# A change to a kernel

A Trainium2 kernel in raw Bass. Each change is traced through the code before it is run; then its result is given, and at the end why.

## The inputs

From the reference program:

~~~python
kernel_name = 'mk_seq_postln_d1_jaxref_r8_14a54f'
~~~

The reference program's inputs, by name, type and shape:

~~~text
L0_attn_hidden_states: float32 [2, 512, 512]
L0_attn_Wq: float32 [512, 4096]
L0_attn_Wk: float32 [512, 1024]
L0_attn_Wv: float32 [512, 1024]
L0_attn_Wo: float32 [4096, 512]
L0_ffn_W_base: float32 [512, 512]
L0_ffn_b_base: float32 [512]
L0_ffn_W_router: float32 [8, 512]
L0_ffn_b_router: float32 [8]
L0_ffn_lora_A: float32 [8, 512, 16]
L0_ffn_lora_B: float32 [8, 16, 512]
~~~

## The kernel

This version passes the check below. Parts that the changes do not touch are left out, as marked.

~~~python
import numpy as np
import concourse.bass as bass
from concourse import mybir
from contextlib import ExitStack
G, B, NI, HG, C = 8, 2, 4, 4, 4
NU, NT = G * B, G * B * NI
SCALE = 128.0 ** -0.5
EPS = 1e-5
NV = 16
TWO15 = 32768.0
DOWN = 2.0 ** -24
BIG = 3.0e38
def v_tile(u, i):
    p, r = divmod(u, 4)
    if u == 0:
        return 0, 4 + i
    if i not in (1, 2):
        return None
    if r == 0:
        return p, 5 + i
    return (p + 1, 2 * r - 3 + i) if p < 3 else None
def v_slot(p, tt):
    return (8 * p + tt) % NV
def new_values(n):
    return [(n + 1) // 2] if n % 2 and (n + 1) // 2 < G // 2 else []
def fetches(u, i):
    g, b = divmod(u, B)
    n = g + 2
    if b and n < G:
        if i == 1:
            return [("wq", n, h) for h in range(HG)] + [("wk", n)] + [("wo", n, h) for h in range(HG)] + [("wv", p, k) for p in new_values(n) for k in range(2)]
    if u == 0 and i == 0:
        return [("wo", 1, h) for h in range(HG)] + [("wv", p, k) for p in new_values(1) for k in range(2)]
    if u == NU - 2:
        return {0: [("lb",), ("wra",)], 1: [("wb", c) for c in range(C)]}.get(i, [])
    return []
def splits(u, i):
    g, b = divmod(u, B)
    n = g + 1
    if n < G:
        if b:
            return {0: [("wo", n, 2), ("wo", n, 3)]}.get(i, [])
        more = [("wv", p, k) for p in new_values(n) for k in range(2)]
        return {1: [("wq", n, 0), ("wk", n)], 2: [("wq", n, h) for h in (1, 2, 3)],
                3: more + [("wo", n, 0), ("wo", n, 1)]}.get(i, [])
    if u == NU - 2:
        return {0: [("lb",)], 1: [("wra",)], 2: [("wb", 0), ("wb", 1)], 3: [("wb", 2), ("wb", 3)]}[i]
    return []
def projections(u, i):
    steps = {0: [("Q", u + 1, 1), ("Q", u + 1, 2)][u == 0:], 1: [("Q", u + 1, 3)], 2: [("Q", u + 2, 0)], 3: [("K", u + 2)]}[i]
    return [x for x in steps if x[1] < NU]
WORK = {"PV": 3, "W": 3, "Q": 12, "K": 12, "Vp": 6, "F": 3}
def shares(others, n):
    total = sum(WORK.get(x[0], 0) for x in others)
    runs, at = [[] for _ in range(n)], 0
    for x in others:
        w = WORK.get(x[0], 0)
        runs[min(n - 1, int(n * (at + w / 2) / total))].append(x)
        at += w
    return runs
def ahead(t, runs):
    for h in range(HG):
        yield ("S", t, h)
# ... lines 64 to 76 left out
def with_maxima(t, runs):
    u, i = divmod(t, NI)
    g, b = divmod(u, B)
    n = 1 if u == 0 else g + 2
    if u == 0 and i == 0:
        runs[3] += [("most", "o", 1), ("most", "v", 1)]
    elif b and n < G and i == 2:
        runs[1] += [("most", "q", n)]
        runs[3] += [("most", "k", n)] + [("most", "v", p) for p in new_values(n)]
    elif b and n < G and i == 3:
        runs[2] += [("most", "o", n)]
    return runs
def reads(name, key):
    if name == "S":
        return [("K_lo", key[0] // NI), ("Q_lo", key[0] // NI, key[1])]
    if name == "PV":
        u = key[0] // NI
        return [("Vp_lo", u // B // 2, 4 * (u % B) + key[1])]
    return [("O_lo", key[0])] if name == "W" else []
# ... lines 96 to 99 left out
        yield from (x for x in held if x in needed)
# ... lines 101 to 105 left out
        elif name in ("K", "Q", "Vp"):
# ... lines 107 to 112 left out
def plan():
    for piece in (("wk", 0), ("x", 0, 0), ("x", 0, 1), ("x", 0, 2), ("x", 0, 3), ("wq", 0, 0), ("wq", 0, 1), ("wq", 0, 2),
                  ("wq", 0, 3), ("x", 1, 0), ("x", 1, 1), ("x", 1, 2), ("x", 1, 3), ("wv", 0, 0), ("wv", 0, 1), ("wo", 0, 0),
                  ("wo", 0, 1), ("wo", 0, 2), ("wo", 0, 3)):
        yield ("fetch", *piece)
    yield ("consts",)
    yield ("rows",)
    yield ("most", "k", 0)
    yield ("most", "x0", 0)
    yield ("most", "x0", 1)
    yield ("most", "x0", 2)
    yield ("warm",)
    yield ("turn", "A")
    yield ("factor", "A")
    yield ("most", "q", 0)
    yield ("turn", "B")
    yield ("wk", 0)
    yield ("x", 0, 0)
    yield ("factor", "B")
# ... lines 132 to 135 left out
    yield ("wq", 0, 1)
    yield ("K", 0)
    yield ("wq", 0, 2)
    yield ("most", "x1", 0)
    yield ("Q", 0, 0)
    yield ("most", "v", 0)
    yield ("wq", 0, 3)
    yield ("Q", 0, 1)
    yield ("turn", "C")
    yield ("S", 0, 0)
    yield ("S", 0, 1)
    yield ("factor", "C")
# ... lines 148 to 168 left out
    yield ("norm", 0, 1)
    yield ("Q", 1, 0)
    yield ("rest", 0, 1)
    yield ("turn", "D")
    for h in range(HG):
        yield ("fetch", "wq", 1, h)
    yield ("fetch", "wk", 1)
    runs = shares([("Vp", 0, 2), ("factor", "D"), ("wo", 0, 0), ("K", 1), ("wo", 0, 1), ("Q", 1, 1), ("wo", 0, 2), ("Vp", 0, 3),
                   ("wo", 0, 3)], 6)
# ... lines 178 to 180 left out
    for t in range(NT):
        u, i = divmod(t, NI)
        g, b = divmod(u, B)
        late = u == NU - 1
        fill = [("W", t - 1, h) for h in range(HG)] if t else []
        fill[0 if i == 1 else len(fill):0 if i == 1 else len(fill)] = projections(u, i)
        if b == 0 and g + 1 < G and i == (g == 0):
            fill[2:2] = [("turn", g + 1)]
            fill[6:6] = [("factor", g + 1)]
        if v_tile(u, i):
            fill += [("Vp", *v_tile(u, i))]
        if u and (i != 1 or u == NU - 2):
            fill[3:3] = splits(u, i)
        pv = [("PV", t, j) for j in range(i + 1)]
        for piece in fetches(u, i):
# ... lines 196 to 274 left out
    yield ("st2", 7)
    yield ("fin", 7)
PIECES = ("wk", "x", "wq", "wv", "wo", "wra", "wb", "lb")
NSC = 6 + 4 * (G - 1)
def column(kind, n):
    if kind == "x":
        return 3 * n
    if n == 0:
        return {"k": 1, "q": 2, "v": 4, "o": 5}[kind]
    return 6 + 4 * (2 * n - 2) + 3 if kind == "v" else 6 + 4 * (n - 1) + "qko".index(kind)
def stage_groups(stage):
    if stage in ("A", "B", "C", "D"):
        return {"A": [("x", 0, 3), ("k", 0, 1)], "B": [("q", 0, 1)], "C": [("x", 1, 1), ("v", 0, 1)], "D": [("o", 0, 1)]}[stage]
    return [(kind, stage, 1) for kind in "qko"] + [("v", p, 1) for p in new_values(stage)]
def maximum_column(kind, n, m=0):
    if kind == "x0":
        return NSC + m
    return column("x", 1) if kind == "x1" else column(kind, n)
def on_dve(name, key):
    if name == "wk":
        return key == (0,)
    if name == "x":
        return key[0] == 0 or key[1] % 2 == 1
    if name == "wq":
        return key in ((0, 0), (0, 2))
    if name == "wv":
        return key == (0, 1)
    return name == "wo" and key[0] == 0 and key[1] % 2 == 0
def on_act_queue(piece):
    return piece in (("x", 0, 1), ("x", 0, 3), ("wq", 0, 1), ("wq", 0, 3))
def raw_slot(name, *key):
    if name == "x":
        return 11 + 4 * key[0] + key[1]
    return {"wq": 0, "wk": 4, "wo": 5, "wv": 9, "lb": 4, "wra": 9, "wb": 0}[name] + (key[-1] if name in ("wq", "wo", "wv", "wb") else 0)
class Seen:
    def __init__(self, engine):
        self.engine, self.most = engine, {}
    def wait_ge(self, sem, n):
        if self.most.get(sem.name, 0) < n:
            self.engine.wait_ge(sem, n)
            self.most[sem.name] = n
def post_ln_block(nc, xT_d, x_d, wq_d, wk_d, wv_d, wo_d, wb_d, wra_d, lb_d, bb_d, br_d, out_d):
    f32, f32r, f16, i32 = mybir.dt.float32, mybir.dt.float32r, mybir.dt.float16, mybir.dt.int32
    ALU, ACT = mybir.AluOpType, mybir.ActivationFunctionType
    ctx = ExitStack()
    with ctx:
        def sb(name, shape, dt=f32):
            return ctx.enter_context(nc.sbuf_tensor(name, shape, dt))
# ... lines 323 to 326 left out
        kT = sb("kT", [128, 2, 2, 512], f16)
        qT = sb("qT", [128, 2, 2, HG, 512], f16)
        v16 = sb("v16", [128, 2, NV, 256], f16)
        rowmax = sb("rowmax", [128, NSC + 3])
        allmax = sb("allmax", [128, NSC])
        bound = sb("bound", [128, NSC])
        power = sb("power", [128, NSC])
        scale_of = sb("scale_of", [128, NSC])
        xpower2 = sb("xpower2", [128, 2])
        xpower = sb("xpower", [128, 2])
        back_of = sb("back_of", [128, G, 4])
        warm = sb("warm", [128, 1])
# ... lines 339 to 342 left out
        y = sb("y", [128, 8, 512])
        mask = sb("mask", [128, 512])
        ident = sb("ident", [128, 128])
        mx = sb("mx", [128, 8])
        rs = sb("rs", [128, 8])
        ri = sb("ri", [128, 2, 8])
        bb = sb("bb", [128, 512])
        br = sb("br", [128, 8])
        ik = sb("ik", [128, 8])
        ones8 = sb("ones8", [128, 8])
        mhalf = sb("mhalf", [128, 1])
# ... lines 354 to 359 left out
        bank = [ctx.enter_context(nc.psum_tensor(f"bank{n}", [128, 512], f32)) for n in range(8)]
# ... lines 361 to 366 left out
        with ExitStack() as early:
            wq = early.enter_context(nc.sbuf_tensor("wq", [128, 2, 2, HG, 512], f16))
            wv = early.enter_context(nc.sbuf_tensor("wv", [128, 2, 1024], f16))
# ... lines 370 to 375 left out
        signals = {
            "K": ["K"], "K_hi": ["kT_hi"], "K_lo": ["kT_lo"], "Q": ["Q"], "Q_hi": ["qT_hi"], "Q_lo": ["qT_lo"],
            "Vp": ["Vp"], "Vp_hi": ["v_hi"], "Vp_lo": ["v_lo"], "O_hi": ["oT_hi"], "O_lo": ["oT_lo"],
            "turn": ["turn"], "factor": ["allmax", "bound", "power", "scales"], "exp": ["exp"], "warm": ["table"],
            "st1": ["st1_bn", "st1_mv", "st1_var", "st1"], "ln1": ["ln1"], "zt": ["zt", "zT_hi", "zT_lo", "zb"],
            "R": ["R"], "base": ["base"],
            "sp": ["ra_half", "ra", "sp0", "sp1", "sp2", "sp3", "sp4", "hw"],
            "ht": ["ht", "hwT_hi", "hwT_lo"],
            "consts": ["mask0", "ident0", "mask", "ident", "mhalf", "ones8", "ik"],
        }
        number, sems, unit = {}, {}, {}
        def count(kind, *key, by=1):
            if kind not in sems:
                sems[kind], number[kind], unit[kind] = ctx.enter_context(nc.semaphore(f"s_{kind}")), {}, by
            number[kind][key] = len(number[kind]) + 1
        def done(kind, *key):
            return sems[kind], number[kind][key] * unit[kind]
        pieces, before, taken = {}, {}, {}
        for name, *key in order:
            if name == "factor":
                if key[0] != "A":
                    count("backs", *key)
                for kind, n, m in stage_groups(*key):
                    if kind == "x":
                        count("xpower", n)
            if name == "fetch":
# ... lines 402 to 409 left out
                    count("scaled", name, *key)
            elif name == "most":
                count("most", *key)
            elif name == "S":
                count("S", *key)
                count("max", *key)
            elif name == "inv":
# ... lines 417 to 453 left out
        def piece_done(name, *key):
            return done("lo_dve" if on_dve(name, key) else "lo_pool", name, *key)
        free = {"S": [(n, None) for n in (0, 1, 2)], "A": [(n, None) for n in (3, 4, 5, 6, 7)]}
        place, freed = {}, {}
        def take(kind, *step):
            place[step], freed[step] = free[kind].pop(0)
        def give(kind, step, *event):
            free[kind].append((place[step], event))
        for step in order:
# ... lines 463 to 473 left out
            elif name == "turn":
                take("S", *step)
            elif name == "factor":
                give("S", ("turn", *key), "allmax", *key)
            elif name == "PV":
                if key[1] == 0:
                    take("A", "PV", key[0])
# ... lines 481 to 517 left out
        def halves(name, key):
            if name == "x":
                return [xT[:, s, key[1], key[0] * 512:(key[0] + 1) * 512] for s in range(2)]
            if name == "wk":
                return [wk[:, key[0] % 2, s, :] for s in range(2)]
            if name == "wq":
                return [wq[:, key[0] % 2, s, key[1], :] for s in range(2)]
            if name == "wv":
                return [wv[:, s, key[1] * 512:(key[1] + 1) * 512] for s in range(2)]
            if name == "wo":
                return [wo[:, key[0] % 2, s, key[1], :] for s in range(2)]
            return wra if name == "wra" else wb[key[0]] if name == "wb" else lb
        def scale_for(name, key):
            if name in ("wra", "wb", "lb"):
                return None
            kind, n = name[-1], key[0]
            stage = {"x": ("A", "C")[n % 2], "k": "A", "q": "B", "v": "C", "o": "D"}[kind]
            if kind != "x" and n:
                stage = 2 * n - 1 if kind == "v" else n
            c = column(kind, n)
            return scale_of[:, c:c + 1], stage
        def raw_of(name, key, blocks=False):
            at = raw_slot(name, *key)
            r = extra[:, at - 11, :] if at > 10 else raw[:, 512 * at:512 * at + (544 if name == "wra" else 512)]
            parts = {"wk": C, "wq": C, "wv": 2, "wra": C}.get(name)
            return r.rearrange("p (c n) -> p c n", c=parts) if parts and blocks else r
        def halves_of_probs(t, h):
            w = 128 * (t % NI + 1)
            both = p16[:, h // 2, 0:4 * w].rearrange("p (s h n) -> p s h n", s=2, h=2)
            return both[:, 0, h % 2, :], both[:, 1, h % 2, :]
        def turned_of(t, j, s):
            w = 128 * (t % NI + 1)
            two = 2 * (t % 2)
            x = pT16[:, two:two + 2, 0:4 * w].rearrange("p a (s h n) -> p a s h n", s=2, h=2)
            return x[:, :, s, :, j * 128:(j + 1) * 128]
        def most_pieces(kind, n):
            if kind == "x0":
                return [("x", 0, c) for c in ((0, 1), (2,), (3,))[n]]
            if kind == "x1":
                return [("x", 1, c) for c in range(C)]
            if kind == "k":
                return [("wk", n)]
            return [("w" + kind, n, h) for h in range(2 if kind == "v" else HG)]
        def most_input(kind, n):
            at, to = (raw_slot(*most_pieces(kind, n)[m]) for m in (0, -1))
            return extra[:, at - 11:to - 10, :].rearrange("p a n -> p (a n)") if at > 10 else raw[:, 512 * at:512 * (to + 1)]
        def score_scale(t):
            u = t // NI
            return back_of[:, u // B, u % B:u % B + 1]
        def scales_back(g, x):
            return done("backs", g if g else "BCD"[x])
        def psum(*step):
            return bank[place[step]]
        block = ctx.enter_context(nc.Block())
        @block.sync
        def _(eng):
            sp_ = Seen(eng)
            for name, *key in order:
                key = tuple(key)
                if name == "fetch":
                    if not on_act_queue(key):
                        for piece in before[key]:
                            sp_.wait_ge(*piece_done(*piece))
                        eng.dma_start(raw_of(key[0], key[1:], True), source(key[0], key[1:])).then_inc(sems[f"raw{pieces[key]}"], 16)
                elif name == "rows":
                    eng.dma_start(bb[:, :], bb_d.rearrange("(a n) -> a n", a=1).to_broadcast([128, 512])).then_inc(sems["bb"], 16)
                    eng.dma_start(br[:, :], br_d.rearrange("(a n) -> a n", a=1).to_broadcast([128, 8])).then_inc(sems["br"], 16)
                    eng.dma_start(y[:, :, :], x_d.rearrange("(k p) n -> p k n", p=128)).then_inc(sems["rows"], 16)
                elif name == "rest":
# ... lines 587 to 595 left out
                    eng.dma_start_transpose(
                        pT16[:, 2 * (t % 2) + q, 0:cols].rearrange("p (c n) -> p c n", n=128),
                        p16[:, q, 0:cols]).then_inc(sems[f"turned{q}"], 16)
                elif name == "fin":
                    k, = key
# ... lines 601 to 604 left out
        def _(eng):
            pool = Seen(eng)
            for name, *key in order:
                key = tuple(key)
                if name == "consts":
                    eng.memset(mask[:, :], 0.0).then_inc(sems["mask0"], 1)
                    eng.memset(ident[:, :], 0.0).then_inc(sems["ident0"], 1)
                    pool.wait_ge(*done("mask0"))
                    eng.affine_select(out=mask[:, 384:512], in_=mask[:, 384:512], compare_op=ALU.is_ge, fill=-BIG,
                                      base=0, pattern=[[-1, 128]], channel_multiplier=1).then_inc(sems["mask"], 1)
                    pool.wait_ge(*done("ident0"))
                    eng.affine_select(out=ident[:, :], in_=ident[:, :], compare_op=ALU.not_equal, fill=1.0,
                                      base=0, pattern=[[-1, 128]], channel_multiplier=1).then_inc(sems["ident"], 1)
                    eng.memset(mhalf[:, :], -0.5).then_inc(sems["mhalf"], 1)
                    eng.memset(ones8[:, :], 1.0).then_inc(sems["ones8"], 1)
                    for m in range(8):
                        made = eng.memset(ik[:, m:m + 1], 1.0 / (m + 1))
                    made.then_inc(sems["ik"], 1)
                elif name in PIECES and not on_dve(name, key):
                    hi, lo = halves(name, key)
                    scale = scale_for(name, key)
                    pool.wait_ge(*done("hi", name, *key))
                    if scale:
                        pool.wait_ge(*done("scales", scale[1]))
                        eng.tensor_scalar(raw_of(name, key), raw_of(name, key), scale[0], None,
                                          ALU.mult).then_inc(sems["scaled"], 1)
                        pool.wait_ge(*done("scaled", name, *key))
                    eng.tensor_tensor(out=lo, in0=raw_of(name, key), in1=hi if scale else hi.bitcast(f32),
                                      op=ALU.subtract).then_inc(sems["lo_pool"], 1)
                elif name == "st1":
                    k, = key
                    n = k % 4
                    pool.wait_ge(*done("st1_mv", k))
                    eng.tensor_scalar(vs[:, n:n + 1], mv[:, n, 1:2], EPS, None, ALU.add).then_inc(sems["st1_var"], 1)
                    pool.wait_ge(*done("st1_var", k))
                    pool.wait_ge(*done("mhalf"))
                    eng.tensor_tensor(out=rstd[:, n:n + 1], in0=vs[:, n:n + 1], in1=mhalf[:, :],
                                      op=ALU.pow).then_inc(sems["st1"], 1)
                elif name == "zt":
                    k, = key
                    pool.wait_ge(*done("bb"))
                    pool.wait_ge(*done("zt", k))
                    eng.tensor_tensor(out=y[:, k, :], in0=y[:, k, :], in1=bb[:, :], op=ALU.add).then_inc(sems["zb"], 1)
                elif name == "st2" or name == "F" and key[0] < 5:
                    k, = key
                    n = k % 4
                    pool.wait_ge(*done("st2_mv", k))
                    eng.tensor_scalar(vs[:, 4 + n:5 + n], mv[:, 4 + n, 1:2], EPS, None, ALU.add).then_inc(sems["st2_var"], 1)
                    pool.wait_ge(*done("st2_var", k))
                    eng.tensor_tensor(out=rstd[:, 4 + n:5 + n], in0=vs[:, 4 + n:5 + n], in1=mhalf[:, :],
                                      op=ALU.pow).then_inc(sems["st2"], 1)
# ... lines 656 to 689 left out
                    eng.activation(warm[:, :], mhalf[:, :], ACT.Exp).then_inc(sems["table"], 1)
# ... lines 691 to 717 left out
                                   accum_out=rs[:, k:k + 1]).then_inc(sems["exp"], 1)
# ... lines 719 to 758 left out
        def _(eng):
            dve = Seen(eng)
            for name, *key in order:
                key = tuple(key)
                if name in PIECES and on_dve(name, key):
                    hi, lo = halves(name, key)
                    scale = scale_for(name, key)
                    dve.wait_ge(*done("scales", scale[1]))
                    dve.wait_ge(*done("hi", name, *key))
                    eng.scalar_tensor_tensor(out=lo, in0=raw_of(name, key), scalar=scale[0], in1=hi, op0=ALU.mult,
                                             op1=ALU.subtract).then_inc(sems["lo_dve"], 1)
                elif name == "K_lo":
                    dve.wait_ge(*done("kT_hi", *key))
                    u, = key
                    eng.scalar_tensor_tensor(out=kT[:, u % 2, 1, :], in0=psum("K", u)[:, :], scalar=DOWN, in1=kT[:, u % 2, 0, :],
                                             op0=ALU.mult, op1=ALU.subtract).then_inc(sems["kT_lo"], 1)
                elif name == "Q_lo":
                    u, h = key
                    dve.wait_ge(*done("qT_hi", u, h))
                    eng.scalar_tensor_tensor(out=qT[:, u % 2, 1, h, :], in0=psum("Q", u, h)[:, :], scalar=DOWN,
                                             in1=qT[:, u % 2, 0, h, :], op0=ALU.mult, op1=ALU.subtract).then_inc(sems["qT_lo"], 1)
                elif name == "Vp_lo":
                    p, tt = key
                    s = v_slot(p, tt)
                    dve.wait_ge(*done("v_hi", p, tt))
                    eng.scalar_tensor_tensor(
                        out=v16[:, 1, s, :], in0=psum("Vp", p, tt)[:, 0:256], scalar=DOWN,
                        in1=v16[:, 0, s, :], op0=ALU.mult, op1=ALU.subtract).then_inc(sems["v_lo"], 1)
                elif name == "most":
                    kind, n = key
                    for piece in most_pieces(kind, n):
                        dve.wait_ge(*done(f"raw{pieces[piece]}", *piece))
                    c = maximum_column(kind, n, n if kind == "x0" else 0)
                    eng.tensor_reduce(out=rowmax[:, c:c + 1], in_=most_input(kind, n), axis=mybir.AxisListType.X, op=ALU.max,
                                      apply_absolute_value=True).then_inc(sems["most"], 1)
                elif name == "factor":
                    stage, = key
                    groups = stage_groups(stage)
                    cols = [column(*x[:2]) for x in groups]
                    c0, c1 = cols[0], cols[-1] + 1
                    dve.wait_ge(*done("turn", stage))
                    if stage == "A":
                        eng.tensor_reduce(out=allmax[:, 0:1], in_=psum("turn", "A")[:, 0:384], axis=mybir.AxisListType.X, op=ALU.max)
                        made = eng.tensor_reduce(out=allmax[:, 1:2], in_=psum("turn", "A")[:, 384:512],
                                                 axis=mybir.AxisListType.X, op=ALU.max)
                    else:
                        made = eng.tensor_reduce(
                            out=allmax[:, c0:c1], in_=psum("turn", stage)[:, 0:128 * (c1 - c0)].rearrange("p (a n) -> p a n", n=128),
                            axis=mybir.AxisListType.X, op=ALU.max)
                    made.then_inc(sems["allmax"], 1)
                    dve.wait_ge(*done("allmax", stage))
                    eng.tensor_scalar(bound[:, c0:c1], allmax[:, c0:c1], 2.0 ** -40, None, ALU.max).then_inc(sems["bound"], 1)
                    dve.wait_ge(*done("bound", stage))
                    eng.tensor_scalar(power[:, c0:c1].bitcast(i32), bound[:, c0:c1].bitcast(i32), 0x7f800000, None,
                                      ALU.bitwise_and).then_inc(sems["power"], 1)
                    dve.wait_ge(*done("power", stage))
                    made = eng.tensor_scalar(scale_of[:, c0:c1].bitcast(i32), power[:, c0:c1].bitcast(i32), -1.0, float(268 << 23),
                                             ALU.mult, ALU.add).then_inc(sems["scales"], 1)
                    for b in range(B):
                        if ("x", b) in [x[:2] for x in groups]:
                            px = power[:, column("x", b):column("x", b) + 1]
                            eng.tensor_scalar(xpower[:, b:b + 1], px, 2.0 ** -18, None, ALU.mult)
                            made = eng.tensor_scalar(xpower2[:, b:b + 1], px, px, -SCALE * 2.0 ** -8, ALU.mult,
                                                     ALU.mult).then_inc(sems["xpower"], 1)
                            dve.wait_ge(*done("xpower", b))
                    n = 0 if stage in ("A", "B", "C", "D") else stage
                    pq, pk, po, pv = (power[:, column(kind, m):column(kind, m) + 1] for kind, m in (
                        ("q", n), ("k", n), ("o", n), ("v", n // 2)))
                    if stage in ("B", "C"):
                        b = "BC".index(stage)
                        made = eng.tensor_scalar(back_of[:, 0, b:b + 1], xpower2[:, b:b + 1], pq, pk, ALU.mult, ALU.mult)
                    elif stage not in ("A", "D"):
                        made = eng.tensor_scalar(back_of[:, n, 0:2], xpower2[:, :], pq, pk, ALU.mult, ALU.mult)
                    if stage not in ("A", "B", "C"):
                        made = eng.tensor_scalar(back_of[:, n, 2:4], xpower[:, :], pv, po, ALU.mult, ALU.mult)
                    if stage != "A":
                        made.then_inc(sems["backs"], 1)
                elif name == "S":
                    t, h = key
                    w = 128 * (t % NI + 1)
                    k = 4 * (t % 2) + h
                    dve.wait_ge(*done("mask"))
                    if t:
                        dve.wait_ge(*done("p_lo", t - 1, h // 2))
                    dve.wait_ge(*scales_back(t // NI // B, t // NI % B))
                    dve.wait_ge(*done("S", t, h))
                    eng.tensor_tensor_reduce(
                        out=pr[:, h, 0:w], in0=psum("S", t, h)[:, 0:w], in1=mask[:, 512 - w:512], scale=score_scale(t), scalar=BIG,
                        op0=ALU.add, op1=ALU.min, accum_out=mx[:, k:k + 1]).then_inc(sems["max"], 1)
                elif name == "inv":
                    t, q = key
                    k = 4 * (t % 2) + 2 * q
                    dve.wait_ge(*done("exp", t, 2 * q + 1))
                    eng.reciprocal(ri[:, 0, k:k + 2], rs[:, k:k + 2]).then_inc(sems["ri0"], 1)
                    dve.wait_ge(*done("ri0", t, q))
                    eng.tensor_scalar(ri[:, 1, k:k + 2], ri[:, 0, k:k + 2], TWO15, None, ALU.mult).then_inc(sems["ri"], 1)
                elif name == "rest":
                    t, q = key
# ... lines 857 to 865 left out
                elif name == "O_lo":
                    t, = key
                    dve.wait_ge(*done("oT_hi", t))
                    eng.scalar_tensor_tensor(
                        out=oT[:, t % 2, 1, :], in0=psum("PV", t)[:, :], scalar=1 / TWO15, in1=oT[:, t % 2, 0, :],
                        op0=ALU.mult, op1=ALU.subtract).then_inc(sems["oT_lo"], 1)
                elif name == "W" and key[1] == HG - 1:
                    t = key[0]
# ... lines 874 to 940 left out
                    eng.tensor_tensor(out=y[:, k, :], in0=psum("base", k)[:, :], in1=y[:, k, :],
                                      op=ALU.add).then_inc(sems["y2"], 1)
# ... lines 943 to 950 left out
        def _(eng):
            pe = Seen(eng)
            half3 = ((0, 0), (0, 1), (1, 0))
            for name, *key in order:
# ... lines 955 to 999 left out
                elif name == "S":
# ... lines 1001 to 1003 left out
                    out = psum("S", t, h)[:, 0:w]
                    pe.wait_ge(*done("kT_lo", u))
                    pe.wait_ge(*done("qT_lo", u, h))
                    for q, k in half3:
                        made = eng.matmul(out, qT[:, u % 2, q, h, i * 128:(i + 1) * 128], kT[:, u % 2, k, 0:w], start=q + k == 0, stop=q == 1)
                    made.then_inc(sems["S"], 1)
                elif name == "PV":
# ... lines 1011 to 1014 left out
                    cols = slice((g % 2) * 128, (g % 2) * 128 + 128)
                    pe.wait_ge(*done("v_lo", g // 2, 4 * b + j))
                    for q in range(2):
                        pe.wait_ge(*done(f"turned{q}", t))
                    out = psum("PV", t)[:, :].rearrange("p (a h n) -> p a h n", a=2, h=2)
                    for a, p in half3:
# ... lines 1021 to 1024 left out
                elif name == "W":
                    t, h = key
                    g = t // NI // B
                    pe.wait_ge(*piece_done("wo", g, h))
                    pe.wait_ge(*done("oT_lo", t))
                    for a, w in half3:
                        made = eng.matmul(psum("W", t)[:, :], oT[:, t % 2, a, h * 128:(h + 1) * 128], wo[:, g % 2, w, h, :],
                                          start=h == 0 and a + w == 0, stop=h == HG - 1 and a == 1)
                    if h == HG - 1:
                        made.then_inc(sems["W"], 1)
                elif name == "turn":
                    stage, = key
                    at = 0
                    for kind, n, m in stage_groups(stage):
                        kind = kind + str(n) if kind == "x" else kind
                        for k in range(m):
                            of = (kind, k if kind == "x0" else 0 if kind == "x1" else n)
                            pe.wait_ge(*done("most", *of))
                            c = maximum_column(*of, k)
                            made = eng.matmul(psum("turn", stage)[:, 128 * at:128 * (at + 1)],
                                              rowmax[:, c:c + 1].to_broadcast([128, 128]), ident[:, :], start=True, stop=True)
                            at += 1
                    made.then_inc(sems["turn"], 1)
                elif name == "zt":
                    k, = key
                    out = psum("zt", k)
                    pe.wait_ge(*done("ln1", k))
                    for c in range(C):
                        made = eng.transpose(out[:, c * 128:(c + 1) * 128], y[:, k, c * 128:(c + 1) * 128], ident[:, :])
                    made.then_inc(sems["zt"], 1)
                elif name == "base":
                    k, c0, c1 = key
                    pe.wait_ge(*done("zT_lo", k))
                    for c in range(c0, c1):
                        pe.wait_ge(*piece_done("wb", c))
                        for z, w in half3:
                            made = eng.matmul(psum("base", k)[:, :], zT[z][:, k % 2, c * 128:(c + 1) * 128], wb[c][w],
                                              start=c == 0 and z + w == 0, stop=False)
                    if c1 == C:
                        made.then_inc(sems["base"], 1)
                elif name == "R":
                    k, = key
                    out = psum("R", k)[:, 0:272].rearrange("p (a n) -> p a n", a=2)
                    pe.wait_ge(*piece_done("wra"))
                    pe.wait_ge(*done("zT_lo", k))
                    for c in range(C):
                        for z in range(2):
# ... lines 1072 to 1074 left out
                elif name == "ht":
                    k, = key
                    pe.wait_ge(*done("hw", k))
                    eng.transpose(psum("ht", k)[:, 0:128], hw[:, k % 2, :], ident[:, :]).then_inc(sems["ht"], 1)
                elif name == "F":
                    k, = key
                    pe.wait_ge(*piece_done("lb"))
                    pe.wait_ge(*done("hwT_lo", k))
                    for h, w in half3:
                        made = eng.matmul(psum("base", k)[:, :], hwT[h][:, k % 2, :], lb[w], start=False, stop=h == 1)
                    made.then_inc(sems["F"], 1)
def kernel(L0_attn_hidden_states, L0_attn_Wq, L0_attn_Wk, L0_attn_Wv, L0_attn_Wo, L0_ffn_W_base, L0_ffn_b_base,
# ... lines 1087 to 1101 left out
    args = [nc.dram_tensor(f"in_{n}", a.shape, mybir.dt.from_np(a.dtype), kind="ExternalInput").ap()
            for n, a in arrays.items()]
    args.append(nc.dram_tensor("out", (1024, 512), mybir.dt.float32, kind="ExternalOutput").ap())
# ... lines 1105 to 1108 left out
~~~

## The check

Each version is built for the chip and then run in the instruction-level simulator with its race detector on. The run must end, and the outputs must be finite and agree with the reference within bounds. A version can fail by a data race, a semaphore race, a deadlock, NaN or inf, wrong values, a read of memory that it has not written, or a refusal by the build. The simulator fills memory that was never written with NaN and refuses most reads of bytes that still belong to an earlier tile. The race detector takes semaphore waits and drains, with what follows from them, as order. Queue order serves between TensorE's matmuls and transposes, except in the row-tile case below; on another engine it does not order a compute instruction's write after an earlier compute instruction's read, whatever the distance. It also counts as data races, when nothing orders them, two engines on one PSUM bank and 32-partition quadrant, reads included; two matmuls from different row tiles of one tiling mode into one bank and quadrant; and two Pool instructions in which different Q7 cores both read or both write the same 16 partitions, the cores being counted from each operand's start partition. A wait on an engine's compute instruction covers its earlier compute instructions. Most reads of SBUF or PSUM bytes last written under another tensor's name are refused, padding included.

## Change 1, to the kernel above

~~~diff
--- before.py
+++ after.py
@@ -77,14 +77,28 @@
 def with_maxima(t, runs):
     u, i = divmod(t, NI)
     g, b = divmod(u, B)
-    n = 1 if u == 0 else g + 2
-    if u == 0 and i == 0:
-        runs[3] += [("most", "o", 1), ("most", "v", 1)]
+    n = g + 2
+    if t == 0:
+        runs[3] += [("bits", ("qk", 1))]
+    elif t == 1:
+        runs[0][0:0] = [("turn", ("qk", 1))]
+        runs[1] += [("factor", ("qk", 1))]
+    elif t == 2:
+        runs[1] += [("most", "v", 1)]
+        runs[5] += [("most", "o", 1), ("bits", ("ov", 1))]
+    elif t == 3:
+        runs[0] += [("turn", ("ov", 1))]
+        runs[1] += [("factor", ("ov", 1))]
     elif b and n < G and i == 2:
         runs[1] += [("most", "q", n)]
-        runs[3] += [("most", "k", n)] + [("most", "v", p) for p in new_values(n)]
+        runs[3] += [("most", "k", n), ("bits", ("qk", n))] + [("most", "v", p) for p in new_values(n)]
     elif b and n < G and i == 3:
-        runs[2] += [("most", "o", n)]
+        runs[0] += [("turn", ("qk", n))]
+        runs[2] += [("most", "o", n), ("bits", ("ov", n))]
+        runs[4] += [("factor", ("qk", n))]
+    elif b == 0 and 0 < g < G - 1 and i == 0:
+        runs[0] += [("turn", ("ov", g + 1))]
+        runs[3] += [("factor", ("ov", g + 1))]
     return runs
 def reads(name, key):
     if name == "S":
@@ -118,13 +132,15 @@
     yield ("consts",)
     yield ("rows",)
     yield ("most", "k", 0)
-    yield ("most", "x0", 0)
-    yield ("most", "x0", 1)
-    yield ("most", "x0", 2)
+    yield ("most", "x", 0, 0)
+    yield ("most", "x", 0, 1)
+    yield ("most", "x", 0, 2)
+    yield ("bits", "A")
     yield ("warm",)
     yield ("turn", "A")
     yield ("factor", "A")
     yield ("most", "q", 0)
+    yield ("bits", "B")
     yield ("turn", "B")
     yield ("wk", 0)
     yield ("x", 0, 0)
@@ -136,11 +152,12 @@
     yield ("wq", 0, 1)
     yield ("K", 0)
     yield ("wq", 0, 2)
-    yield ("most", "x1", 0)
+    yield ("most", "x", 1)
     yield ("Q", 0, 0)
     yield ("most", "v", 0)
     yield ("wq", 0, 3)
     yield ("Q", 0, 1)
+    yield ("bits", "C")
     yield ("turn", "C")
     yield ("S", 0, 0)
     yield ("S", 0, 1)
@@ -169,6 +186,7 @@
     yield ("norm", 0, 1)
     yield ("Q", 1, 0)
     yield ("rest", 0, 1)
+    yield ("bits", "D")
     yield ("turn", "D")
     for h in range(HG):
         yield ("fetch", "wq", 1, h)
@@ -184,9 +202,6 @@
         late = u == NU - 1
         fill = [("W", t - 1, h) for h in range(HG)] if t else []
         fill[0 if i == 1 else len(fill):0 if i == 1 else len(fill)] = projections(u, i)
-        if b == 0 and g + 1 < G and i == (g == 0):
-            fill[2:2] = [("turn", g + 1)]
-            fill[6:6] = [("factor", g + 1)]
         if v_tile(u, i):
             fill += [("Vp", *v_tile(u, i))]
         if u and (i != 1 or u == NU - 2):
@@ -275,21 +290,15 @@
     yield ("st2", 7)
     yield ("fin", 7)
 PIECES = ("wk", "x", "wq", "wv", "wo", "wra", "wb", "lb")
-NSC = 6 + 4 * (G - 1)
-def column(kind, n):
-    if kind == "x":
-        return 3 * n
-    if n == 0:
-        return {"k": 1, "q": 2, "v": 4, "o": 5}[kind]
-    return 6 + 4 * (2 * n - 2) + 3 if kind == "v" else 6 + 4 * (n - 1) + "qko".index(kind)
-def stage_groups(stage):
-    if stage in ("A", "B", "C", "D"):
-        return {"A": [("x", 0, 3), ("k", 0, 1)], "B": [("q", 0, 1)], "C": [("x", 1, 1), ("v", 0, 1)], "D": [("o", 0, 1)]}[stage]
-    return [(kind, stage, 1) for kind in "qko"] + [("v", p, 1) for p in new_values(stage)]
-def maximum_column(kind, n, m=0):
-    if kind == "x0":
-        return NSC + m
-    return column("x", 1) if kind == "x1" else column(kind, n)
+STAGES = {"A": [("x", 0), ("k", 0)], "B": [("q", 0)], "C": [("x", 1), ("v", 0)], "D": [("o", 0)]}
+for n in range(1, G):
+    STAGES["qk", n] = [("q", n), ("k", n)]
+    STAGES["ov", n] = [("o", n)] + [("v", m) for m in new_values(n)]
+COLUMN = {x: c for c, x in enumerate(x for stage in STAGES.values() for x in stage)}
+STAGE = {x: stage for stage, found in STAGES.items() for x in found}
+NSC = len(COLUMN)
+def columns(stage):
+    return COLUMN[STAGES[stage][0]], COLUMN[STAGES[stage][-1]] + 1
 def on_dve(name, key):
     if name == "wk":
         return key == (0,)
@@ -314,7 +323,7 @@
             self.engine.wait_ge(sem, n)
             self.most[sem.name] = n
 def post_ln_block(nc, xT_d, x_d, wq_d, wk_d, wv_d, wo_d, wb_d, wra_d, lb_d, bb_d, br_d, out_d):
-    f32, f32r, f16, i32 = mybir.dt.float32, mybir.dt.float32r, mybir.dt.float16, mybir.dt.int32
+    f32, f32r, f16, bf16, i32 = mybir.dt.float32, mybir.dt.float32r, mybir.dt.float16, mybir.dt.bfloat16, mybir.dt.int32
     ALU, ACT = mybir.AluOpType, mybir.ActivationFunctionType
     ctx = ExitStack()
     with ctx:
@@ -327,9 +336,10 @@
         kT = sb("kT", [128, 2, 2, 512], f16)
         qT = sb("qT", [128, 2, 2, HG, 512], f16)
         v16 = sb("v16", [128, 2, NV, 256], f16)
-        rowmax = sb("rowmax", [128, NSC + 3])
-        allmax = sb("allmax", [128, NSC])
+        rowmax = sb("rowmax", [128, NSC])
+        xmax = sb("xmax", [128, 3])
         bound = sb("bound", [128, NSC])
+        rowpower = sb("rowpower", [128, NSC])
         power = sb("power", [128, NSC])
         scale_of = sb("scale_of", [128, NSC])
         xpower2 = sb("xpower2", [128, 2])
@@ -343,6 +353,7 @@
         y = sb("y", [128, 8, 512])
         mask = sb("mask", [128, 512])
         ident = sb("ident", [128, 128])
+        ident16 = sb("ident16", [128, 128], bf16)
         mx = sb("mx", [128, 8])
         rs = sb("rs", [128, 8])
         ri = sb("ri", [128, 2, 8])
@@ -376,12 +387,12 @@
         signals = {
             "K": ["K"], "K_hi": ["kT_hi"], "K_lo": ["kT_lo"], "Q": ["Q"], "Q_hi": ["qT_hi"], "Q_lo": ["qT_lo"],
             "Vp": ["Vp"], "Vp_hi": ["v_hi"], "Vp_lo": ["v_lo"], "O_hi": ["oT_hi"], "O_lo": ["oT_lo"],
-            "turn": ["turn"], "factor": ["allmax", "bound", "power", "scales"], "exp": ["exp"], "warm": ["table"],
+            "bits": ["bound", "rowpower"], "turn": ["turn"], "factor": ["power", "scales", "backs"], "exp": ["exp"], "warm": ["table"],
             "st1": ["st1_bn", "st1_mv", "st1_var", "st1"], "ln1": ["ln1"], "zt": ["zt", "zT_hi", "zT_lo", "zb"],
             "R": ["R"], "base": ["base"],
             "sp": ["ra_half", "ra", "sp0", "sp1", "sp2", "sp3", "sp4", "hw"],
             "ht": ["ht", "hwT_hi", "hwT_lo"],
-            "consts": ["mask0", "ident0", "mask", "ident", "mhalf", "ones8", "ik"],
+            "consts": ["mask0", "ident0", "mask", "ident", "mhalf", "ones8", "ik", "ident16_0", "ident16"],
         }
         number, sems, unit = {}, {}, {}
         def count(kind, *key, by=1):
@@ -393,9 +404,7 @@
         pieces, before, taken = {}, {}, {}
         for name, *key in order:
             if name == "factor":
-                if key[0] != "A":
-                    count("backs", *key)
-                for kind, n, m in stage_groups(*key):
+                for kind, n in STAGES[key[0]]:
                     if kind == "x":
                         count("xpower", n)
             if name == "fetch":
@@ -410,6 +419,11 @@
                     count("scaled", name, *key)
             elif name == "most":
                 count("most", *key)
+            elif name == "bits":
+                if key[0] == "A":
+                    count("most", "x", 0)
+                for kind in signals[name]:
+                    count(kind, *key)
             elif name == "S":
                 count("S", *key)
                 count("max", *key)
@@ -474,7 +488,7 @@
             elif name == "turn":
                 take("S", *step)
             elif name == "factor":
-                give("S", ("turn", *key), "allmax", *key)
+                give("S", ("turn", *key), "power", *key)
             elif name == "PV":
                 if key[1] == 0:
                     take("A", "PV", key[0])
@@ -530,12 +544,9 @@
         def scale_for(name, key):
             if name in ("wra", "wb", "lb"):
                 return None
-            kind, n = name[-1], key[0]
-            stage = {"x": ("A", "C")[n % 2], "k": "A", "q": "B", "v": "C", "o": "D"}[kind]
-            if kind != "x" and n:
-                stage = 2 * n - 1 if kind == "v" else n
-            c = column(kind, n)
-            return scale_of[:, c:c + 1], stage
+            of = (name[-1], key[0])
+            c = COLUMN[of]
+            return scale_of[:, c:c + 1], STAGE[of]
         def raw_of(name, key, blocks=False):
             at = raw_slot(name, *key)
             r = extra[:, at - 11, :] if at > 10 else raw[:, 512 * at:512 * at + (544 if name == "wra" else 512)]
@@ -550,22 +561,20 @@
             two = 2 * (t % 2)
             x = pT16[:, two:two + 2, 0:4 * w].rearrange("p a (s h n) -> p a s h n", s=2, h=2)
             return x[:, :, s, :, j * 128:(j + 1) * 128]
-        def most_pieces(kind, n):
-            if kind == "x0":
-                return [("x", 0, c) for c in ((0, 1), (2,), (3,))[n]]
-            if kind == "x1":
-                return [("x", 1, c) for c in range(C)]
+        def most_pieces(kind, n, m=None):
+            if kind == "x":
+                return [("x", n, c) for c in (range(C) if m is None else ((0, 1), (2,), (3,))[m])]
             if kind == "k":
                 return [("wk", n)]
             return [("w" + kind, n, h) for h in range(2 if kind == "v" else HG)]
-        def most_input(kind, n):
-            at, to = (raw_slot(*most_pieces(kind, n)[m]) for m in (0, -1))
+        def most_input(*of):
+            at, to = (raw_slot(*most_pieces(*of)[m]) for m in (0, -1))
             return extra[:, at - 11:to - 10, :].rearrange("p a n -> p (a n)") if at > 10 else raw[:, 512 * at:512 * (to + 1)]
         def score_scale(t):
             u = t // NI
             return back_of[:, u // B, u % B:u % B + 1]
         def scales_back(g, x):
-            return done("backs", g if g else "BCD"[x])
+            return done("backs", ("ov" if x == 2 else "qk", g) if g else "BCD"[x])
         def psum(*step):
             return bank[place[step]]
         block = ctx.enter_context(nc.Block())
@@ -615,6 +624,10 @@
                     pool.wait_ge(*done("ident0"))
                     eng.affine_select(out=ident[:, :], in_=ident[:, :], compare_op=ALU.not_equal, fill=1.0,
                                       base=0, pattern=[[-1, 128]], channel_multiplier=1).then_inc(sems["ident"], 1)
+                    eng.memset(ident16[:, :], 0.0).then_inc(sems["ident16_0"], 1)
+                    pool.wait_ge(*done("ident16_0"))
+                    eng.affine_select(out=ident16[:, :], in_=ident16[:, :], compare_op=ALU.not_equal, fill=1.0,
+                                      base=0, pattern=[[-1, 128]], channel_multiplier=1).then_inc(sems["ident16"], 1)
                     eng.memset(mhalf[:, :], -0.5).then_inc(sems["mhalf"], 1)
                     eng.memset(ones8[:, :], 1.0).then_inc(sems["ones8"], 1)
                     for m in range(8):
@@ -785,54 +798,52 @@
                         out=v16[:, 1, s, :], in0=psum("Vp", p, tt)[:, 0:256], scalar=DOWN,
                         in1=v16[:, 0, s, :], op0=ALU.mult, op1=ALU.subtract).then_inc(sems["v_lo"], 1)
                 elif name == "most":
-                    kind, n = key
-                    for piece in most_pieces(kind, n):
+                    for piece in most_pieces(*key):
                         dve.wait_ge(*done(f"raw{pieces[piece]}", *piece))
-                    c = maximum_column(kind, n, n if kind == "x0" else 0)
-                    eng.tensor_reduce(out=rowmax[:, c:c + 1], in_=most_input(kind, n), axis=mybir.AxisListType.X, op=ALU.max,
+                    to = xmax[:, key[2]:key[2] + 1] if len(key) > 2 else rowmax[:, COLUMN[key]:COLUMN[key] + 1]
+                    eng.tensor_reduce(out=to, in_=most_input(*key), axis=mybir.AxisListType.X, op=ALU.max,
                                       apply_absolute_value=True).then_inc(sems["most"], 1)
+                elif name == "bits":
+                    stage, = key
+                    c0, c1 = columns(stage)
+                    if stage == "A":
+                        for m in range(3):
+                            dve.wait_ge(*done("most", "x", 0, m))
+                        eng.tensor_reduce(out=rowmax[:, c0:c0 + 1], in_=xmax[:, :], axis=mybir.AxisListType.X,
+                                          op=ALU.max).then_inc(sems["most"], 1)
+                    for of in STAGES[stage]:
+                        dve.wait_ge(*done("most", *of))
+                    eng.tensor_scalar(bound[:, c0:c1], rowmax[:, c0:c1], 2.0 ** -40, None, ALU.max).then_inc(sems["bound"], 1)
+                    dve.wait_ge(*done("bound", stage))
+                    eng.tensor_scalar(rowpower[:, c0:c1].bitcast(i32), bound[:, c0:c1].bitcast(i32), 0x7f800000, None,
+                                      ALU.bitwise_and).then_inc(sems["rowpower"], 1)
                 elif name == "factor":
                     stage, = key
-                    groups = stage_groups(stage)
-                    cols = [column(*x[:2]) for x in groups]
-                    c0, c1 = cols[0], cols[-1] + 1
+                    c0, c1 = columns(stage)
                     dve.wait_ge(*done("turn", stage))
-                    if stage == "A":
-                        eng.tensor_reduce(out=allmax[:, 0:1], in_=psum("turn", "A")[:, 0:384], axis=mybir.AxisListType.X, op=ALU.max)
-                        made = eng.tensor_reduce(out=allmax[:, 1:2], in_=psum("turn", "A")[:, 384:512],
-                                                 axis=mybir.AxisListType.X, op=ALU.max)
-                    else:
-                        made = eng.tensor_reduce(
-                            out=allmax[:, c0:c1], in_=psum("turn", stage)[:, 0:128 * (c1 - c0)].rearrange("p (a n) -> p a n", n=128),
-                            axis=mybir.AxisListType.X, op=ALU.max)
-                    made.then_inc(sems["allmax"], 1)
-                    dve.wait_ge(*done("allmax", stage))
-                    eng.tensor_scalar(bound[:, c0:c1], allmax[:, c0:c1], 2.0 ** -40, None, ALU.max).then_inc(sems["bound"], 1)
-                    dve.wait_ge(*done("bound", stage))
-                    eng.tensor_scalar(power[:, c0:c1].bitcast(i32), bound[:, c0:c1].bitcast(i32), 0x7f800000, None,
-                                      ALU.bitwise_and).then_inc(sems["power"], 1)
+                    eng.tensor_reduce(out=power[:, c0:c1], in_=psum("turn", stage)[:, 0:128 * (c1 - c0)].rearrange("p (a n) -> p a n", n=128),
+                                      axis=mybir.AxisListType.X, op=ALU.max).then_inc(sems["power"], 1)
                     dve.wait_ge(*done("power", stage))
-                    made = eng.tensor_scalar(scale_of[:, c0:c1].bitcast(i32), power[:, c0:c1].bitcast(i32), -1.0, float(268 << 23),
-                                             ALU.mult, ALU.add).then_inc(sems["scales"], 1)
-                    for b in range(B):
-                        if ("x", b) in [x[:2] for x in groups]:
-                            px = power[:, column("x", b):column("x", b) + 1]
-                            eng.tensor_scalar(xpower[:, b:b + 1], px, 2.0 ** -18, None, ALU.mult)
-                            made = eng.tensor_scalar(xpower2[:, b:b + 1], px, px, -SCALE * 2.0 ** -8, ALU.mult,
-                                                     ALU.mult).then_inc(sems["xpower"], 1)
+                    eng.tensor_scalar(scale_of[:, c0:c1].bitcast(i32), power[:, c0:c1].bitcast(i32), -1.0, float(268 << 23),
+                                      ALU.mult, ALU.add).then_inc(sems["scales"], 1)
+                    p = {of: power[:, c:c + 1] for of, c in COLUMN.items()}
+                    for kind, b in STAGES[stage]:
+                        if kind == "x":
+                            eng.tensor_scalar(xpower[:, b:b + 1], p[kind, b], 2.0 ** -18, None, ALU.mult)
+                            eng.tensor_scalar(xpower2[:, b:b + 1], p[kind, b], p[kind, b], -SCALE * 2.0 ** -8, ALU.mult,
+                                              ALU.mult).then_inc(sems["xpower"], 1)
                             dve.wait_ge(*done("xpower", b))
-                    n = 0 if stage in ("A", "B", "C", "D") else stage
-                    pq, pk, po, pv = (power[:, column(kind, m):column(kind, m) + 1] for kind, m in (
-                        ("q", n), ("k", n), ("o", n), ("v", n // 2)))
                     if stage in ("B", "C"):
                         b = "BC".index(stage)
-                        made = eng.tensor_scalar(back_of[:, 0, b:b + 1], xpower2[:, b:b + 1], pq, pk, ALU.mult, ALU.mult)
-                    elif stage not in ("A", "D"):
-                        made = eng.tensor_scalar(back_of[:, n, 0:2], xpower2[:, :], pq, pk, ALU.mult, ALU.mult)
-                    if stage not in ("A", "B", "C"):
-                        made = eng.tensor_scalar(back_of[:, n, 2:4], xpower[:, :], pv, po, ALU.mult, ALU.mult)
+                        out, x, one, two = back_of[:, 0, b:b + 1], xpower2[:, b:b + 1], ("q", 0), ("k", 0)
+                    elif stage == "D":
+                        out, x, one, two = back_of[:, 0, 2:4], xpower[:, :], ("v", 0), ("o", 0)
+                    elif stage != "A":
+                        n = stage[1]
+                        out, x = (back_of[:, n, 0:2], xpower2[:, :]) if stage[0] == "qk" else (back_of[:, n, 2:4], xpower[:, :])
+                        one, two = (("q", n), ("k", n)) if stage[0] == "qk" else (("v", n // 2), ("o", n))
                     if stage != "A":
-                        made.then_inc(sems["backs"], 1)
+                        eng.tensor_scalar(out, x, p[one], p[two], ALU.mult, ALU.mult).then_inc(sems["backs"], 1)
                 elif name == "S":
                     t, h = key
                     w = 128 * (t % NI + 1)
@@ -1034,16 +1045,13 @@
                         made.then_inc(sems["W"], 1)
                 elif name == "turn":
                     stage, = key
-                    at = 0
-                    for kind, n, m in stage_groups(stage):
-                        kind = kind + str(n) if kind == "x" else kind
-                        for k in range(m):
-                            of = (kind, k if kind == "x0" else 0 if kind == "x1" else n)
-                            pe.wait_ge(*done("most", *of))
-                            c = maximum_column(*of, k)
-                            made = eng.matmul(psum("turn", stage)[:, 128 * at:128 * (at + 1)],
-                                              rowmax[:, c:c + 1].to_broadcast([128, 128]), ident[:, :], start=True, stop=True)
-                            at += 1
+                    c0, c1 = columns(stage)
+                    pe.wait_ge(*done("ident16"))
+                    pe.wait_ge(*done("rowpower", stage))
+                    for c in range(c0, c1):
+                        upper = rowpower[:, c:c + 1].bitcast(bf16)[:, 1:2]
+                        made = eng.matmul(psum("turn", stage)[:, 128 * (c - c0):128 * (c - c0 + 1)], upper.to_broadcast([128, 128]),
+                                          ident16[:, :], start=True, stop=True)
                     made.then_inc(sems["turn"], 1)
                 elif name == "zt":
                     k, = key
~~~

### Trace

1. Hunks in the diff's order.
   - `with_maxima`: new steps `bits`, `turn` and `factor` placed in `runs`.
   - `plan`: `("most","x",0,m)`, `("most","x",1)` and `bits` for A, B, C, D; the old per-group turn/factor removed from `fill`.
   - `STAGES`, `COLUMN`, `STAGE`, `NSC`, `columns` replace the old column functions.
   - Tensors: `rowmax` shrinks, `allmax` goes, `xmax`, `rowpower`, `ident16` (bf16) arrive.
   - `signals`: `bits` gets `bound`, `rowpower`; `factor` gets `power`, `scales`, `backs`; `consts` gets two more.
   - Counting: the guarded `count("backs", *key)` is removed; `bits` A counts an extra `most`.
   - The S bank is given back at `power`. `scale_for`, `most_pieces`, `scales_back` are rekeyed.
   - Pool builds `ident16`; DVE has a `bits` branch and a rewritten `factor`; PE's `turn` uses bf16 operands.

2. Columns. A holds x0, k0 in 0, 1; B holds q0 in 2; C holds x1, v0 in 3, 4; D holds o0 in 5; `("qk",1)` holds 6, 7; `("ov",1)` holds o1, v1 in 8, 9. `new_values` is non-empty for 1, 3, 5 and empty for 7, so NSC = 6 + 14 + 7 + 3 = 30. Each stage is contiguous and at most two columns wide, so a turn writes at most 256 fp32 columns of one bank. The tensors fit their indices.

3. Is `xmax` written before it is read? The three `most` reductions write columns 0 to 2. `bits` A runs `dve.wait_ge(*done("most", "x", 0, m))` for each m, then reduces into `rowmax[:, 0:1]`. `most` numbers run k0 = 1, then x pieces 2, 3, 4, then `count("most", "x", 0)` = 5, and the increments match in that order. The following `dve.wait_ge(*done("most", *of))` covers columns 0 and 1 before `bound`. This holds.

4. Is the bf16 view right? `rowpower` keeps only the exponent bits through `0x7f800000`, all in the upper half-word; `bitcast(bf16)[:, 1:2]` picks that half of a little-endian word, at a 2-byte aligned address. The product with `ident16` puts each partition's power of two, exactly, on all output rows. The maximum of the powers equals the power of the maximum. Values are unchanged. PE waits for `ident16` and for `rowpower` of the stage, whose writers are the Pool `affine_select` and the DVE `bitwise_and`. Both operands are bf16 in SBUF and the output is fp32 in PSUM, as TensorE needs.

5. `ident16` on Pool: the memset increments `ident16_0`, `pool.wait_ge(*done("ident16_0"))` orders the select after it, and the select increments `ident16`. Counted once each in `consts`, incremented once each.

6. PSUM release. The only DVE reader of a turn bank is now the `tensor_reduce` that increments `power`, and `give("S", ("turn", *key), "power", *key)` names that event. The next taker waits for the right reader.

7. Counts of `factor`'s semaphores. `power` is incremented once per stage, A included, and `scales` too. Is `backs` the same? Before, `signals["factor"]` did not list it, and it was counted under `if key[0] != "A"`. The increment sat under `if stage != "A"`. Now the guarded count is gone and `"factor": ["power", "scales", "backs"]` lists it for every factor step. The line that applies `signals` to a factor is among those left out, but the old code waited on `done("allmax", stage)`, `done("bound", stage)` and `done("power", stage)` for stage A, with no other printed counter for them; so that hidden line counted A, and it is unchanged. `backs` therefore gets A = 1, B = 2, C = 3, D = 4, `("qk",1)` = 5, and so on to 18 in all.

8. Increments of `backs` in the new DVE code: only `if stage != "A": eng.tensor_scalar(out, x, p[one], p[two], ...).then_inc(sems["backs"], 1)`. No other printed line increments it. So after factor B the value is 1, after C 2, after D 3, and 17 at the end. Every named value is one above what its own stage reaches.

9. First waiter in the DVE stream. Printed plan order: `turn` C, `S` 0 0, `S` 0 1, `factor` C. At `S` (0, 0), t = 0, `scales_back(0, 0)` gives `done("backs", "B")` = value 2. DVE has issued factors A and B only, so the semaphore stands at 1. The increment to 2 belongs to factor C, which comes later on DVE's own in-order queue. DVE waits for itself. No `max` for (0, 0) is ever raised, so the scores never proceed.

10. Could a reordering in the left-out helpers (`ahead`, `evicted`) rescue it? `evicted` is partly hidden, but the printed plan places factor C after both S steps explicitly. Even were the early wait met, a wait on `("ov", 7)` names 18 and only 17 increments exist; `scales_back(g, 2)` covers that key, though its users are in hidden lines. Any wait on `("qk", 1)` would also just move one stage later.

11. Does something fail sooner? Factor A: the reduce to `power` is waited for before `scales`; `xpower` for b = 0 is counted by the loop over `STAGES[key[0]]` and incremented once; `backs` is skipped, so `one` and `two` being unset is harmless. Factor B: `xpower2` was waited for through `xpower`, and `power` columns 1 and 2 through `power`; the output is `back_of[:, 0, 0:1]`. No race appears there. The two instructions on `xpower` and `xpower2` write different tensors, and the wait on the second covers the first.

12. `with_maxima` at t = 2 uses `runs[5]`; the length comes from left-out lines, so that index cannot be checked here. For t = 0 to 3 the order is bits, turn, factor for `("qk",1)`, and `most`, bits, turn, factor for `("ov",1)`, each consistent.

13. Weighing. The certain fault is the extra `backs` count for stage A against an increment that excludes A. It holds on every schedule and is met at the very first score tile, ahead of any output. The values and orders of the bf16 turn seem sound. The forecast is that DVE stops at its `backs` wait for 2 with the semaphore at 1, and the other engines stall behind it: a deadlock.

Verdict before the run: it deadlocks (chance of passing: 3 in 100).

### Result

The version deadlocked.

~~~text
DeadlockException: Deadlock detected!
simulate(): machine quiescent with 44 timeline(s) still parked — deadlock:
  core 0 I-1035: parked on SemWait { wait: SyncWait { sync_type: semaphore, id: 151, ant_name: Some("s_max"), wait_mode: sem_ge_imm, wait_value: Some(1), wait_reg: None }, receive_overhead_ns: 8 }
  core 0 I-2827: parked on SemWait { wait: SyncWait { sync_type: semaphore, id: 139, ant_name: Some("s_backs"), wait_mode: sem_ge_imm, wait_value: Some(2), wait_reg: None }, receive_overhead_ns: 11 }
  core 0 I-5748: parked on SemWait { wait: SyncWait { sync_type: semaphore, id: 149, ant_name: Some("s_qT_lo"), wait_mode: sem_ge_imm, wait_value: Some(2), wait_reg: None }, receive_overhead_ns: 29 }
[cut]
~~~

## Trying a fix

Steps 7 to 9 of the trace found this fault: I-2827 waits for s_backs at 2, the value counted for stage B, while factor B can raise it only to 1. The s_max wait for 1 follows from it; the s_qT_lo wait for 2 likely does.

~~~diff
--- before.py
+++ after.py
@@ -388,5 +388,5 @@
             "K": ["K"], "K_hi": ["kT_hi"], "K_lo": ["kT_lo"], "Q": ["Q"], "Q_hi": ["qT_hi"], "Q_lo": ["qT_lo"],
             "Vp": ["Vp"], "Vp_hi": ["v_hi"], "Vp_lo": ["v_lo"], "O_hi": ["oT_hi"], "O_lo": ["oT_lo"],
-            "bits": ["bound", "rowpower"], "turn": ["turn"], "factor": ["power", "scales", "backs"], "exp": ["exp"], "warm": ["table"],
+            "bits": ["bound", "rowpower"], "turn": ["turn"], "factor": ["power", "scales"], "exp": ["exp"], "warm": ["table"],
             "st1": ["st1_bn", "st1_mv", "st1_var", "st1"], "ln1": ["ln1"], "zt": ["zt", "zT_hi", "zT_lo", "zb"],
             "R": ["R"], "base": ["base"],
@@ -405,4 +405,6 @@
         for name, *key in order:
             if name == "factor":
+                if key[0] != "A":
+                    count("backs", *key)
                 for kind, n in STAGES[key[0]]:
                     if kind == "x":
~~~

With A left out of the count, B, C and D name 1, 2 and 3, and the last stage names 17, exactly the number of increments. The wait at score tile (0, 0) is then met by factor B. No memory or instruction is added. The remaining risk is a fault hidden behind the early stop, such as the new places of turn and factor against left-out splits; the printed orders look consistent, so a pass is likely. Chance of passing: 86 in 100.

The patched version passed the check.

The pass bears out that the counts and increments of `backs` agree, and it shows that no further fault stops the check; the patched version was not run on a chip. The function `splits`, called left out before the run, is printed; what is left out are the lines that merge the runs with the rest of the order. The patch cures the fault and adds no wait. It gives up only the move of the `backs` count from the guarded line into `signals["factor"]`; the rest of the change stands. An increment of `backs` in factor A would be another place to mend, untested. Neither hunk was tested alone.

## Why change 1 failed

The deciding rule comes from the code: `done` turns a key's place in the count into the value waited for, so for each key that is waited for, the increments up to its own must number its place in the count. Before the change, `if key[0] != "A": count("backs", *key)` matched the guard `if stage != "A"` on the increment. A chip would likely hang too (not run): nothing else printed raises `backs`, and the hang guide of the Trainium skill names an unsatisfiable semaphore wait as a cause of hangs.

The trace in hindsight. The forecast before the first run was right. Steps 7 to 9 decided it, and they hold. Recounted: 4 lettered stages and 14 others make 18 counts against 17 increments, and `NSC` is 30, as written. Step 7 rested on the left-out line that applies `signals` to a factor step, inferred from the old waits for stage A; the parked value bears it out. Step 10 left the hidden helpers open, and the result shows that they did not rescue the wait. Step 12 left the `runs[5]` index open; the program was built and the patched version does not touch that line, so it is in range.

To carry over. When a conditionally counted semaphore is moved into a shared signal table, compare for every stage the number counted with the guard on its increment, then check the first wait that uses the shifted value.
